# A change to a kernel

A Trainium2 kernel in Tile. Each change is traced through the code before it is run; then its result is given, and at the end why.

## The inputs

From the reference program:

~~~python
kernel_name = 'mk_conv_preact_d4_conv_nchw256_f1c7cb'
~~~

The reference program's inputs, by name, type and shape:

~~~text
x: float32 [4, 256, 56, 56]
L0_conv_reduce_w: float32 [64, 256]
L0_conv_reduce_b: float32 [64]
L0_conv_span_w: float32 [784, 64]
L0_conv_span_b: float32 [784]
L1_conv_w1: float32 [256, 256, 3, 3]
L1_conv_g1: float32 [256]
L1_conv_b1: float32 [256]
L1_conv_rm1: float32 [256]
L1_conv_rv1: float32 [256]
L1_conv_w2: float32 [256, 256, 3, 3]
L1_conv_g2: float32 [256]
L1_conv_b2: float32 [256]
L1_conv_rm2: float32 [256]
L1_conv_rv2: float32 [256]
L2_conv_w1: float32 [64, 256]
L2_conv_bn1_gamma: float32 [64]
L2_conv_bn1_beta: float32 [64]
L2_conv_bn1_mean: float32 [64]
L2_conv_bn1_var: float32 [64]
L2_conv_w2: float32 [784, 64]
L2_conv_b2: float32 [784]
L2_conv_bn2_gamma: float32 [256]
L2_conv_bn2_beta: float32 [256]
L2_conv_bn2_mean: float32 [256]
L2_conv_bn2_var: float32 [256]
L3_conv_W: float32 [256, 256]
L3_conv_b: float32 [256]
~~~

## The kernel

This version passes the check below. Parts that the changes do not touch are left out, as marked.

~~~python
from contextlib import ExitStack
import numpy as np
import concourse.bass as bass
import concourse.tile as tile
from concourse import mybir
from concourse._compat import with_exitstack
from concourse.masks import make_identity
F32 = mybir.dt.float32
AF = mybir.ActivationFunctionType
ALU = mybir.AluOpType
PSUM = bass.MemoryType.PSUM
DRAM = bass.MemoryType.DRAM
P = 128
B, C, H, W = 4, 256, 56, 56
NB = C // P
HW = H * W
PAD = 3
HP, WP = H + 2 * PAD, W + 2 * PAD
R = 64
G, GC = 16, 16
GB = P // GC
KK = 7
CR = 8
NCHUNK = H // CR
GN_EPS = 1e-5
BN_EPS = 1e-5
TY, TX = 3, 8
QY, QX = TY + KK - 1, TX + KK - 1
Q = QY * QX
NTY, NTX = -(-H // TY), W // TX
# ... lines 31 to 41 left out
WT, WPOS = W // 4, 6
CV_ROWS = 20
C1_ROWS = [(0, 20), (20, 38), (38, 56)]
C2_ROWS = [(0, 16), (16, 36), (36, 56)]
ST_ROWS = 4
(L1_G1, L1_B1, L1_M1, L1_V1, L1_G2, L1_B2, L1_M2, L1_V2, L2_G, L2_B, L2_M, L2_V, L3_B) = range(13)
(L0_RB, L2_G1, L2_B1, L2_M1, L2_V1) = range(5)
def run(g):
    for _ in g:
        pass
# ... lines 52 to 71 left out
):
    nc = tc.nc
    const = ctx.enter_context(tc.tile_pool(name="const", bufs=1))
    small = ctx.enter_context(tc.tile_pool(name="small", bufs=3))
# ... lines 76 to 113 left out
    bn = {}
    def batch_norms():
# ... lines 116 to 124 left out
        s1, t1 = bn_fold("bn1", by_channel, L1_G1, L1_B1, L1_M1, L1_V1, NB)
        s2, t2 = bn_fold("bn2", by_channel, L1_G2, L1_B2, L1_M2, L1_V2, NB)
# ... lines 127 to 133 left out
        bn.update(par=par_of, s1=s1, t1=t1, s2=s2, t2=t2, s3=s3, t3=t3, s4=s4_of, t4=t4)
    norm_sb = const.tile([P, 4, B, 2, NB], F32, name="norm_sb")
    norms = [[[norm_sb[:, i, b, k, :] for k in range(2)] for b in range(B)] for i in range(4)]
    def new_sums(n, pool, bufs=2):
        return pool.tile([P, n, 6], F32, name="st", bufs=bufs)
    def norm_steps(st, one_bank, layer, b, cb):
        rstd, shift = (t[:, cb : cb + 1] for t in norms[layer][b])
        mv = small.tile([P, 2], F32, name="mv")
        nc.vector.bn_aggr(mv, st)
        yield
        ps = one_bank()
        nc.tensor.matmul(ps[:, 0:1], gavg_sb, mv[:, 0:1], start=True, stop=True)
        yield
        gm = small.tile([P, 1], F32, name="gm")
        nc.vector.tensor_copy(gm, ps[:, 0:1])
        d = small.tile([P, 1], F32, name="d")
        nc.vector.tensor_sub(d, mv[:, 0:1], gm)
        nc.vector.tensor_mul(d, d, d)
        nc.vector.tensor_add(d, d, mv[:, 1:2])
        yield
        ps = one_bank()
        nc.tensor.matmul(ps[:, 0:1], gavg_sb, d, start=True, stop=True)
        yield
        rsqrt_eps(rstd, ps[:, 0:1], GN_EPS)
        yield
        nc.vector.scalar_tensor_tensor(shift, gm, -1.0, rstd, ALU.mult, ALU.mult)
        yield
    def mark():
        return len(nc.cur_bb.bb.instructions)
    def in_order(since):
        last = {}
        for i in nc.cur_bb.bb.instructions[since:]:
            if i.engine in last:
                tc.add_manual_dep(
                    i,
                    last[i.engine].name,
                    mybir.DependencyInfo(mybir.DependencyClass.NoSync, mybir.DependencyReason.DATA),
                    reason="program order",
                )
            last[i.engine] = i
    def field(t):
        return t[:, ZF : ZF + KK * QX].rearrange("p (y x) -> p y x", x=QX)[:, :, :KK]
    def involution_layer(layer, xin, xout, red, span, sb):
        with ExitStack() as es:
            wpool = es.enter_context(tc.tile_pool(name="iw", bufs=1))
            big = es.enter_context(tc.tile_pool(name="ibig", bufs=1))
            work = es.enter_context(tc.tile_pool(name="iwork", bufs=2))
            banks = es.enter_context(tc.tile_pool(name="banks", bufs=4, space=PSUM))
            def two_banks():
                return banks.tile([P, 2, 512], F32, name="ps")
            def one_bank():
                return two_banks()[:, 0, :]
            xs_of = {}
            def load(b, cb, parts=1):
                t = big.tile([P, HW], F32, name="xs", bufs=3)
                xs_of[b, cb] = t
                n = NCHUNK // parts
                for j in range(0, NCHUNK, n):
                    at = slice(j * CR * W, min(j + n, NCHUNK) * CR * W)
                    nc.sync.dma_start(t[:, at], xin[b][cb][:, at])
# ... lines 194 to 200 left out
            def make_tables(z_sb, zb_sb, span, sb, scratch, eng):
# ... lines 202 to 229 left out
                pair = two_banks()
# ... lines 231 to 246 left out
            def sums(b, cb):
# ... lines 248 to 252 left out
            sums_of = {}
            units = [(b, cb) for b in range(B) for cb in range(NB)]
            columns = [(b, cb, tx) for b, cb in units for tx in range(NTX)]
# ... lines 256 to 258 left out
            def next_strip():
# ... lines 260 to 262 left out
                rstd, shift = (t[:, cb : cb + 1] for t in norms[layer][b])
                st = strip_sb
                strips.append(st)
                lo, hi = max(0, tx * TX - PAD), min(W, tx * TX + TX + PAD)
                at = lo - (tx * TX - PAD)
# ... lines 268 to 280 left out
            def next_windows():
# ... lines 282 to 286 left out
                ps = two_banks().rearrange("p i n -> p (i n)")
# ... lines 288 to 291 left out
                for j in range(1, TY):
                    cut = TY * QX * j
                    at = window(j)
                    nc.sync.dma_start(xw[: Q - cut, at : at + n, :], xw[cut:Q, 0:n, :])
                    eng = nc.sync if layer == 2 or j == 1 else nc.gpsimd
                    eng.dma_start(xw[Q - cut : Q, at : at + n, :], xw[:cut, 1 : 1 + n, :])
            h_of = {}
            def bottleneck(b):
                rstd, shift = norms[layer][b]
# ... lines 301 to 307 left out
                ps = one_bank()
# ... lines 309 to 322 left out
                for j in range(NH):
                    rows = min(ROWS_H, H - j * ROWS_H)
                    ps = one_bank()
# ... lines 326 to 342 left out
            def tap_matrices(b, cb, hooks):
                hp = h_of[b]
                kt = big.tile([Q, GB, TP // PB, NT, PB], F32, name="kt")
                for n in range(GB // 2 * TP // PB):
                    gp, pb = divmod(n, TP // PB)
                    ps = two_banks()
# ... lines 349 to 360 left out
                    if n % 4 == 1:
                        for i in range(2):
                            for k in range(PB):
                                nc.scalar.activation(
# ... lines 365 to 367 left out
                                    bias=zb_sb[:, cb * GB + g0 + i, p0 + k : p0 + k + 1],
# ... lines 369 to 381 left out
            def apply(b, cb, kt, tx, xw):
                img = xs_of[b, cb].rearrange("p (h w) -> p h w", w=W)
                y0 = 0
                for ng, tys, nty, rows in O_PARTS:
                    pair = two_banks()
# ... lines 387 to 403 left out
                    part = un.rearrange("p (i n) -> p i n", i=nb)
# ... lines 405 to 433 left out
            def gx_tile():
                return work.tile([P, CR * W], F32, name="gx", bufs=3)
# ... lines 436 to 439 left out
                    xs_of[None] = big.tile([P, HW], F32, name="xs", bufs=3)
                return xs_of[None][:, at : at + n]
            def channel_mean(b, cb):
                xs = xs_of[b, cb]
                rstd, shift = norms[3][b]
                if cb == 0:
                    first_of[b] = small.tile([P, NB], F32, name="first")
# ... lines 447 to 460 left out
                ps = one_bank()
                pair = two_banks()
                for j in range(4):
                    at = slice(32 * j, 32 * j + 32)
                    nc.tensor.matmul(ps[at, 0:1], by[1], one, start=True, stop=True)
                for j in range(NCHUNK):
                    at = slice(32 * (j % 4), 32 * (j % 4) + 32)
                    nc.tensor.matmul(
                        pair[at, j // 4, : CR * W], by[0], xs[:, j * CR * W : (j + 1) * CR * W], start=True, stop=True
                    )
                add = small.tile([P, 1], F32, name="add")
                nc.vector.tensor_copy(add, ps[:, 0:1])
                for k in range(2):
                    n = min(4, NCHUNK - 4 * k)
                    ms = dead(b, cb, (2 * cb + k) * CR * W, CR * W)
                    nc.scalar.activation(
                        ms[: 32 * n], pair[: 32 * n, k, : CR * W], AF.Identity, bias=add[: 32 * n]
                    )
                    nc.sync.dma_start(m_dram[b][cb][4 * k : 4 * k + n], ms[0 : 32 * n : 32])
                nc.sync.dma_start(m2_of[cb], m_dram[b][cb].rearrange("j (r w) -> (j r) w", w=W))
                yield
            def gate_factors(b):
                w3_sb = [dead(b, 1, 4 * CR * W + ci * C, C) for ci in range(NB)]
                for ci in range(NB):
                    nc.sync.dma_start(w3_sb[ci], w3[ci * P : (ci + 1) * P])
                cf = small.tile([P, NB], F32, name="cf")
                cf_of[b] = cf
                yield
                for co in range(NB):
                    ps = one_bank()
                    for ci in range(NB):
                        nc.tensor.matmul(
                            ps[:, 0:1],
                            w3_sb[ci][:, co * P : (co + 1) * P],
                            first_of[b][:, ci : ci + 1],
                            start=(ci == 0),
                            stop=(ci == NB - 1),
                        )
                    nc.scalar.activation(
                        cf[:, co : co + 1], ps[:, 0:1], AF.Sigmoid, bias=cp[:, co, L3_B : L3_B + 1]
                    )
                yield
                ps = one_bank()
                for i in range(2):
                    at = slice(i * R, i * R + W)
                    for cb in range(NB):
                        nc.tensor.matmul(
                            ps[at, :H],
                            m2_of[cb],
                            cs_sb[:, i * H : (i + 1) * H],
# ... lines 511 to 513 left out
                yield
                for i in range(2):
                    at = slice(i * R, i * R + W)
                    nc.vector.tensor_copy(half[at], ps[at, :H])
                yield
                ps = one_bank()
                nc.tensor.matmul(ps[:H, :W], half, cs2_sb, start=True, stop=True)
                scale = small.tile([P, NB], F32, name="gscale")
                bias = small.tile([P, NB], F32, name="gbias")
                nc.vector.tensor_mul(scale, cf, norms[3][b][0])
                nc.vector.tensor_scalar_add(scale, scale, 1.0)
                nc.vector.tensor_mul(bias, cf, norms[3][b][1])
                gate_of[b] = scale, bias
                yield
                sf = small.tile([H, W], F32, name="sf", bufs=1)
                nc.vector.tensor_copy(sf, ps[:H, :W])
                nc.sync.dma_start(sf_dram[b].rearrange("j (r w) -> (j r) w", w=W), sf)
                yield
            sf_of, gate_of = {}, {}
            def gate_chunk(b, j, cb):
                rstd, shift = norms[3][b]
                at = slice(j * CR * W, (j + 1) * CR * W)
                if cb == 0:
                    sf_of[b] = work.tile([P, CR * W], F32, name="sfb", bufs=2)
                    nc.gpsimd.dma_start(sf_of[b], sf_dram[b][j : j + 1].to_broadcast([P, CR * W]))
                sf = sf_of[b]
                xs = gx_tile()
                nc.gpsimd.dma_start(xs, xout[b][cb][:, at])
                yield
                xn = work.tile([P, CR * W], F32, name="gn", bufs=1)
                nc.gpsimd.tensor_scalar(
                    xn, xs, rstd[:, cb : cb + 1], shift[:, cb : cb + 1], ALU.mult, ALU.add
                )
                scale, bias = (t[:, cb : cb + 1] for t in gate_of[b])
                nc.gpsimd.tensor_scalar(xs, xs, scale, bias, ALU.mult, ALU.add)
                nc.gpsimd.tensor_tensor(xn, xn, sf, ALU.mult)
                nc.gpsimd.tensor_tensor(xs, xs, xn, ALU.add)
                nc.gpsimd.dma_start(ov[b, cb][:, at], xs)
                yield
            def last_gates(b):
                rstd, shift = norms[3][b]
                for j in range(NCHUNK):
                    at = slice(j * CR * W, (j + 1) * CR * W)
                    sf = one_bank()[:, : CR * W]
# ... lines 558 to 566 left out
                    for cb in range(NB):
                        xs = xs_of[b, cb][:, at]
                        xn = gx_tile()
                        nc.scalar.activation(
                            xn, xs, AF.Identity, bias=shift[:, cb : cb + 1], scale=rstd[:, cb : cb + 1]
                        )
                        nc.vector.scalar_tensor_tensor(xn, sf, cf_of[b][:, cb : cb + 1], xn, ALU.add, ALU.mult)
                        eng = nc.vector if cb == 1 else nc.gpsimd
                        eng.tensor_tensor(xs, xs, xn, ALU.add)
                        (nc.sync if cb == 1 else nc.gpsimd).dma_start(ov[b, cb][:, at], xs)
            def step(g):
                return lambda: next(g, None)
            def place(hooks, g, at):
                for n in at:
                    hooks.setdefault(n, []).append(step(g))
            def norm_of(layer, b, cb, st):
                return norm_steps(st, one_bank, layer, b, cb)
            hooks0 = {}
            if layer == 0:
                for cb in range(NB):
                    run(sums(0, cb))
                    run(norm_of(0, 0, cb, sums_of[0, cb]))
                scratch = big.tile([P, HW], F32, name="xs", bufs=3)
                run(bottleneck(0))
                run(make_tables(z_sb, zb_sb, span, sb, scratch, nc.scalar))
                batch_norms()
                n0 = NB * KK * KK * GB + KK * KK + ZN
                z2 = scratch[:, n0 : n0 + G // 2 * ZN].rearrange("p (g z) -> p g z", g=G // 2)
                n0 += G // 2 * ZN
                zb2 = scratch[:Q, n0 : n0 + G * TP].rearrange("p (g t) -> p g t", g=G)
                tables2 = make_tables(z2, zb2, span2, sb2, scratch, nc.sync)
# ... lines 598 to 600 left out
                since = mark()
                place(hooks0, tables2, (3, 14, 21))
                hooks0.setdefault(22, []).append(save)
            else:
                since = mark()
                nc.scalar.dma_start(z_sb, z2_dram)
                nc.scalar.dma_start(zb_sb, zb2_dram)
                run(bottleneck(0))
            next_strip()
            for i in range(NXW):
                hooks0.setdefault(2 + 5 * i, []).extend((next_windows, next_strip))
            def last_column(sums):
                return lambda: sums(NTX - 1)
            def load_step(b, cb):
                return lambda: load(b, cb)
            chunks, begun = [], [0, 0]
            def advance(i):
                def go():
                    if begun[i] < len(chunks):
                        next(chunks[begun[i]], None)
# ... lines 621 to 624 left out
            for u, (b, cb) in enumerate(units):
                hooks = hooks0 if u == 0 else {}
                if prev is not None:
                    pb, pc, st, last_sums = prev
                    hooks.setdefault(1, []).append(last_column(last_sums))
                    place(hooks, norm_of(layer + 1, pb, pc, st), (2, 6, 7, 11, 12, 13))
                    if layer == 2:
                        place(hooks, channel_mean(pb, pc), (13, 17))
                        if pc == 1:
                            place(hooks, gate_factors(pb), (17, 24, 27, 28, 30, 31))
                    if layer == 2 and cb == 1 and b > 0:
                        for n in (16, 22, 28):
                            hooks.setdefault(n, []).extend((next_gate, next_load))
                if b + 1 < B:
                    n = (23 if u == 0 else 16) if layer == 0 else (26, 21)[cb]
                    hooks.setdefault(n, []).append(load_step(b + 1, cb))
                if layer == 0 and cb == 1 and b + 1 < B:
                    place(hooks, norm_of(0, b + 1, 0, sums_of[b + 1, 0]), (15, 19, 20, 24, 25, 26))
                kt = tap_matrices(b, cb, hooks)
                early = [[] for _ in range(NTX)]
                late = [[] for _ in range(NTX)]
                if b + 1 < B:
                    if layer == 0:
                        g = sums(b + 1, cb)
                        if cb == 0:
                            for tx in range(NTX):
                                late[tx].append(step(g))
                        else:
                            late[0] += [step(g)] * 4
                            late[1] += [step(g)] * 4
                            def norm_last():
                                yield from norm_of(0, b + 1, 1, sums_of[b + 1, 1])
                            g = norm_last()
                            late[1].append(step(g))
                            late[2] += [step(g)] * 2
                            late[3] += [step(g)] * 3
                            g = bottleneck(b + 1)
                            late[3].append(step(g))
                            late[4] += [step(g)] * 4
                            late[5] += [step(g)] * 3
                            early[6] += [step(g)] * 2
                    elif cb == 1:
                        g = bottleneck(b + 1)
                        late[0].append(step(g))
                        late[1] += [step(g)] * 2
                        for tx in range(2, 6):
                            late[tx].append(step(g))
                        early[6] += [step(g)] * 2
# ... lines 673 to 675 left out
                        late[1] += [next_load, next_load]
                    for tx in range(2, NTX) if cb == 0 else range(NTX - 1):
                        late[tx] += [next_gate, next_load]
                st = new_sums(NTX, work, 3)
                img = xs_of[b, cb].rearrange("p (h w) -> p h w", w=W)
                def column_sums(tx, st=st, img=img):
                    nc.vector.bn_stats(st[:, tx, :], img[:, :, tx * TX : (tx + 1) * TX])
                for tx in range(NTX):
                    for f in early[tx]:
                        f()
                    apply(b, cb, kt, tx, xws[u * NTX + tx])
                    next_windows()
                    next_strip()
                    if tx > 0:
                        column_sums(tx - 1)
                    for f in late[tx]:
                        f()
                if layer == 0 or b + 1 < B:
                    (nc.gpsimd if layer == 0 else nc.sync).dma_start(xout[b][cb], xs_of[b, cb])
                prev = b, cb, st, column_sums
            b, cb, st, last_sums = prev
            last_sums(NTX - 1)
            run(norm_of(layer + 1, b, cb, st))
            if layer == 2:
                factors = gate_factors(b)
                run(channel_mean(b, cb))
                for _ in range(4):
                    next(factors)
                last_gates(b)
            in_order(since)
    def conv_layer(xin, xout):
# ... lines 707 to 742 stand in the diff
            ph2 = wpool.tile([P, 4, NB, H + 2, WT + 1], F32, name="ph2")
            nc.gpsimd.memset(ph2[:, 0, :, :, 0:1], 0.0)
            nc.gpsimd.memset(ph2[:, 1, :, :, WT : WT + 1], 0.0)
# ... lines 746 to 902 stand in the diff
def _layout(inputs):
    f = {k: np.asarray(v) for k, v in inputs.items()}
    def span(w):
        w = w.reshape(NB, GB, KK * KK, R).transpose(0, 3, 2, 1)
        return w.reshape(NB * R, KK * KK, GB)
    def span_bias(b):
        return np.repeat(b.reshape(G, KK * KK), GC, axis=0)
    def conv(w):
        return w.transpose(1, 2, 3, 0).reshape(C, 9, C)
    cpar = [f[f"L1_conv_{n}"] for n in ("g1", "b1", "rm1", "rv1", "g2", "b2", "rm2", "rv2")]
    cpar += [f[f"L2_conv_bn2_{n}"] for n in ("gamma", "beta", "mean", "var")]
    cpar += [f["L3_conv_b"]]
    rpar = [f["L0_conv_reduce_b"]]
    rpar += [f[f"L2_conv_bn1_{n}"] for n in ("gamma", "beta", "mean", "var")]
    n = np.arange(H)
    angle = 2.0 * np.pi * ((n[:, None] * n[None, :]) % H) / H
    cos, sin = np.cos(angle), np.sin(angle)
    cs2 = np.zeros((P, W))
    cs2[:W] = cos
    cs2[R : R + W] = -sin
    arrays = {
        "x": f["x"],
        "red0": f["L0_conv_reduce_w"].T,
        "red2": f["L2_conv_w1"].T,
        "span0": span(f["L0_conv_span_w"]),
        "span2": span(f["L2_conv_w2"]),
        "sb0": span_bias(f["L0_conv_span_b"]),
        "sb2": span_bias(f["L2_conv_b2"]),
        "wc1": conv(f["L1_conv_w1"]),
        "wc2": conv(f["L1_conv_w2"]),
# ... lines 933 to 939 left out
    return {k: np.ascontiguousarray(v) for k, v in arrays.items()}
def kernel(**inputs):
    import concourse.bacc as _bacc
    from concourse.bass_utils import run_bass_kernel_spmd as _run
    nc = _bacc.Bacc("TRN2", target_bir_lowering=False, num_devices=1)
    arrays, args = {}, []
    for name, a in _layout(inputs).items():
        arrays[f"in_{name}_dram"] = a
        args.append(
            nc.dram_tensor(f"in_{name}_dram", a.shape, mybir.dt.from_np(a.dtype), kind="ExternalInput").ap()
        )
    args.append(nc.dram_tensor("out_0_dram", (B, C, H, W), F32, kind="ExternalOutput").ap())
# ... lines 952 to 955 left out
~~~

## The check

Each version is built for the chip and then run in the instruction-level simulator with its race detector on. The run must end, and the outputs must be finite and agree with the reference within bounds. A version can fail by a data race, a semaphore race, a deadlock, NaN or inf, wrong values, a read of memory that it has not written, or a refusal by the build. The simulator fills memory that was never written with NaN and refuses most reads of bytes that still belong to an earlier tile. Tile gives a tile its slot at its first write; tiles of one tag take their slots in the order in which the code first writes them, while other ready work may be reordered; a deadlock over slots is found when the kernel is built. The race detector takes semaphore waits and drains, with what follows from them, as order. Queue order serves between TensorE's matmuls and transposes, except in the row-tile case below; on another engine it does not order a compute instruction's write after an earlier compute instruction's read, whatever the distance. It also counts as data races, when nothing orders them, two engines on one PSUM bank and 32-partition quadrant, reads included; two matmuls from different row tiles of one tiling mode into one bank and quadrant; and two Pool instructions in which different Q7 cores both read or both write the same 16 partitions, the cores being counted from each operand's start partition. A wait on an engine's compute instruction covers its earlier compute instructions. Most reads of SBUF or PSUM bytes last written under another tensor's name are refused, padding included.

## Change 1, to the kernel above

~~~diff
--- before.py
+++ after.py
@@ -707,36 +707,43 @@
         with ExitStack() as es:
             wpool = es.enter_context(tc.tile_pool(name="cw", bufs=1))
             work = es.enter_context(tc.tile_pool(name="cwork", bufs=2))
-            mm_ps = es.enter_context(tc.tile_pool(name="cmm_ps", bufs=6, space=PSUM))
-            gn_ps = es.enter_context(tc.tile_pool(name="cgn_ps", bufs=2, space=PSUM))
+            mm_ps = es.enter_context(tc.tile_pool(name="cmm_ps", bufs=8, space=PSUM))
             def one_bank():
-                return gn_ps.tile([P, 512], F32, name="gn")
-            xb_of = {}
-            def load(b):
-                xb_of[b] = work.tile([P, NB, HW], F32, name="xb", bufs=1)
-                y0 = 0
-                for _, y1 in C1_ROWS:
-                    y1 = min(H, y1 + 1)
-                    for cb in range(NB):
-                        nc.sync.dma_start(xb_of[b][:, cb, y0 * W : y1 * W], xin[b][cb][:, y0 * W : y1 * W])
-                    y0 = y1
-            u_sb = [wpool.tile([P, NB, 3, WPOS, C], F32, name=f"u{i}_sb") for i in range(2)]
-            def weights(i):
-                u, wc = u_sb[i], (wc1, wc2)[i]
+                return mm_ps.tile([P, 512], F32, name="mm")
+            tt, stt = nc.vector.tensor_tensor, nc.vector.scalar_tensor_tensor
+            ptt = nc.gpsimd.tensor_tensor
+            u1_sb = wpool.tile([P, NB, 4, WPOS, C], F32, name="u1_sb")
+            u2_sb = wpool.tile([P, NB, 3, WPOS, C], F32, name="u2_sb")
+            def new_xr():
+                return work.tile([P, CV_ROWS * W], F32, name="xr")
+            def row_weights(u, wc):
+                ws = []
                 for ci in range(NB):
                     w = wc[ci * P : (ci + 1) * P].rearrange("c (y x) n -> c y x n", y=3)
-                    w1 = work.tile([P, 3, C], F32, name="w1")
-                    nc.scalar.dma_start(u[:, ci, :, 0, :], w[:, :, 0, :])
-                    nc.scalar.dma_start(u[:, ci, :, 5, :], w[:, :, 2, :])
+                    w1 = new_xr()[:, : 3 * C].rearrange("p (y n) -> p y n", y=3)
+                    nc.scalar.dma_start(u[:, ci, :3, 0, :], w[:, :, 0, :])
+                    nc.scalar.dma_start(u[:, ci, :3, 5, :], w[:, :, 2, :])
                     nc.scalar.dma_start(w1, w[:, :, 1, :])
-                    w0, w2 = u[:, ci, :, 0, :], u[:, ci, :, 5, :]
-                    u1, u2, u3, u4 = (u[:, ci, :, k, :] for k in range(1, 5))
-                    nc.vector.tensor_tensor(u2, w0, w2, ALU.add)
-                    nc.vector.tensor_tensor(u1, u2, w1, ALU.add)
-                    nc.vector.tensor_tensor(u2, u2, w1, ALU.subtract)
-                    nc.vector.scalar_tensor_tensor(u4, w2, 4.0, w0, ALU.mult, ALU.add)
-                    nc.vector.scalar_tensor_tensor(u3, w1, 2.0, u4, ALU.mult, ALU.add)
-                    nc.vector.scalar_tensor_tensor(u4, w1, -2.0, u4, ALU.mult, ALU.add)
+                    ws.append((w1, *(u[:, ci, :3, k, :] for k in range(WPOS))))
+                yield
+                for w1, w0, u1, u2, u3, u4, w2 in ws:
+                    tt(u2, w0, w2, ALU.add)
+                    tt(u1, u2, w1, ALU.add)
+                    tt(u2, u2, w1, ALU.subtract)
+                    yield
+                for w1, w0, u1, u2, u3, u4, w2 in ws:
+                    stt(u4, w2, 4.0, w0, ALU.mult, ALU.add)
+                    stt(u3, w1, 2.0, u4, ALU.mult, ALU.add)
+                    stt(u4, w1, -2.0, u4, ALU.mult, ALU.add)
+                    yield
+            def column_weights(ci, ks, eng):
+                at = slice(ks[0], ks[1] + 1, ks[1] - ks[0])
+                w0, w1, w2, w3_ = (u1_sb[:, ci, y, at, :] for y in range(4))
+                s = work.tile([P, 2 * NB, CV_ROWS // 2 * WT], F32, name="v2", bufs=5)
+                s = s.rearrange("p a n -> p (a n)")[:, : 2 * C].rearrange("p (k n) -> p k n", k=2)
+                eng.tensor_tensor(s, w0, w2, ALU.add)
+                eng.tensor_tensor(w3_, s, w1, ALU.subtract)
+                eng.tensor_tensor(w1, s, w1, ALU.add)
             ph1 = wpool.tile([P, 4, CV_ROWS + 2, WT + 1], F32, name="ph1")
             nc.gpsimd.memset(ph1[:, 0, :, 0:1], 0.0)
             nc.gpsimd.memset(ph1[:, 1, :, WT : WT + 1], 0.0)
@@ -746,157 +753,359 @@
             for j in range(4):
                 for y in (0, H + 1):
                     nc.gpsimd.memset(ph2[:, j, :, y, :], 0.0)
-            norm_of = {}
-            def norm(b):
+            scale_of = {}
+            def scales(b):
                 rstd, shift = norms[1][b]
-                shift2 = small.tile([P, NB], F32, name="shift2")
-                nc.vector.tensor_add(shift2, shift, bn["t2"])
-                norm_of[b] = rstd, shift, shift2
+                t = small.tile([P, 3, NB], F32, name="cscale")
+                nc.vector.tensor_add(t[:, 0, :], shift, bn["t2"])
+                nc.vector.reciprocal(t[:, 1, :], rstd)
+                nc.vector.tensor_mul(t[:, 1, :], t[:, 1, :], bn["s2"])
+                nc.vector.tensor_scalar_mul(t[:, 2, :], t[:, 1, :], 1.0 / 6)
+                scale_of[b] = t
+            s1_6 = wpool.tile([P, NB], F32, name="s1_6")
+            nc.vector.tensor_scalar_mul(s1_6, bn["s1"], 1.0 / 6)
+            n_chunks = 3 * B
+            xb_of, v_of, v2_of, xr_of = {}, {}, {}, {}
+            def rows1(i):
+                y0, y1 = C1_ROWS[i % 3]
+                return y0, y1, max(0, y0 - 1), min(H, y1 + 1)
+            def load(i, ci):
+                _, _, lo, hi = rows1(i)
+                xb = work.tile([P, (CV_ROWS + 2) * W], F32, name="xb", bufs=1)
+                xb_of[i, ci] = xb
+                nc.sync.dma_start(xb[:, : (hi - lo) * W], xin[i // 3][ci][:, lo * W : hi * W])
+            def load_residual(i, co):
+                y0, y1 = C2_ROWS[i % 3]
+                xr = new_xr()
+                xr_of[i, co] = xr
+                nc.sync.dma_start(xr[:, : (y1 - y0) * W], xin[i // 3][co][:, y0 * W : y1 * W])
+            def phases(i, ci):
+                y0, y1, lo, hi = rows1(i)
+                n, r0 = y1 - y0 + 2, lo - (y0 - 1)
+                rstd, shift = norms[1][i // 3]
+                if y0 == 0:
+                    nc.vector.memset(ph1[:, :, 0, :], 0.0)
+                if y1 == H:
+                    nc.vector.memset(ph1[:, :, n - 1, :], 0.0)
+                xr = xb_of[i, ci][:, : (hi - lo) * W].rearrange("p (r t j) -> p j r t", t=WT, j=4)
+                for j in range(4):
+                    q, t0 = (j + 1) % 4, (j + 1) // 4
+                    nc.scalar.activation(
+                        ph1[:, q, r0 : r0 + hi - lo, t0 : t0 + WT],
+                        xr[:, j],
+                        AF.Identity,
+                        bias=shift[:, ci : ci + 1],
+                        scale=rstd[:, ci : ci + 1],
+                    )
+                    yield
             def transform(v, ci, ph, n):
                 d = [ph[:, j, :, :WT] for j in range(4)] + [ph[:, j, :, 1:] for j in range(2)]
                 vs = [v[:, k, ci, : n * WT].rearrange("p (r t) -> p r t", t=WT) for k in range(WPOS)]
+                ptt(vs[0], d[0], d[2], ALU.subtract)
+                ptt(vs[5], d[5], d[3], ALU.subtract)
+                yield
                 tmp = [work.tile([P, CV_ROWS + 2, WT], F32, name=f"d{k}", bufs=1) for k in range(3)]
                 a, c, e = (t[:, :n] for t in tmp)
-                tt, stt = nc.vector.tensor_tensor, nc.vector.scalar_tensor_tensor
                 stt(a, d[2], -4.0, d[4], ALU.mult, ALU.add)
+                yield
                 stt(c, d[1], -4.0, d[3], ALU.mult, ALU.add)
+                yield
                 tt(vs[1], a, c, ALU.add)
+                yield
                 tt(vs[2], a, c, ALU.subtract)
+                yield
                 tt(c, d[4], d[2], ALU.subtract)
+                yield
                 tt(e, d[3], d[1], ALU.subtract)
+                yield
                 stt(vs[3], e, 2.0, c, ALU.mult, ALU.add)
+                yield
                 stt(vs[4], e, -2.0, c, ALU.mult, ALU.add)
-                tt(a, d[0], d[2], ALU.subtract)
-                stt(vs[0], c, 0.25, a, ALU.mult, ALU.add)
-                tt(a, d[5], d[3], ALU.subtract)
-                stt(vs[5], e, -4.0, a, ALU.mult, ALU.add)
-            def new_v():
-                return work.tile([P, WPOS, NB, (CV_ROWS + 2) * WT], F32, name="v")
-            def input1(b, i):
-                y0, y1 = C1_ROWS[i]
+                yield
+                stt(vs[0], c, 0.25, vs[0], ALU.mult, ALU.add)
+                yield
+                stt(vs[5], e, -4.0, vs[5], ALU.mult, ALU.add)
+                yield
+            def new_v(key):
+                v_of[key] = work.tile([P, WPOS, NB, (CV_ROWS + 2) * WT], F32, name="v")
+                return v_of[key]
+            def input1(i, ci):
+                y0, y1, _, _ = rows1(i)
                 n = y1 - y0 + 2
-                lo, hi = max(0, y0 - 1), min(H, y1 + 1)
-                rstd, shift, _ = norm_of[b]
-                v = new_v()
+                v = new_v((1, i)) if ci == 0 else v_of[1, i]
+                yield from transform(v, ci, ph1[:, :, :n, :], n)
+            def input2(i, ci):
+                y0, y1 = C2_ROWS[i % 3]
+                v = new_v((2, i)) if ci == 0 else v_of[2, i]
+                yield from transform(v, ci, ph2[:, :, ci, y0 : y1 + 2, :], y1 - y0 + 2)
+            def columns(i, k):
+                y0, y1, _, _ = rows1(i)
+                m = (y1 - y0) // 2
+                v = v_of[1, i][:, k]
+                top, bottom = (
+                    v[:, :, r * WT : (r + 2 * m) * WT].rearrange("p c (r e t) -> p c e r t", e=2, t=WT) for r in (0, 2)
+                )
+                d = [top[:, :, 0], top[:, :, 1], bottom[:, :, 0], bottom[:, :, 1]]
+                for pair in (((1, 2, ALU.add), (2, 1, ALU.subtract)), ((0, 2, ALU.subtract), (1, 3, ALU.subtract))):
+                    t = work.tile([P, 2 * NB, CV_ROWS // 2 * WT], F32, name="v2", bufs=5)
+                    v2_of.setdefault((i, k), []).append(t)
+                    for e, (p, q, op) in enumerate(pair):
+                        o = t[:, e * NB : (e + 1) * NB, : m * WT].rearrange("p c (r t) -> p c r t", t=WT)
+                        ptt(o, d[p], d[q], op)
+            def y_tile(k):
+                return work.tile([P, NB * CV_ROWS * WT], F32, name=f"y{k}", bufs=1)
+            KS = (1, 2, 3, 4, 0, 5)
+            def run_all(items, n):
+                for _ in range(min(n, len(items))):
+                    items.pop(0)()
+            def conv1(i, after, tail):
+                y0, y1, _, _ = rows1(i)
+                n = y1 - y0
+                m = n // 2 * WT
+                mi = {k: y_tile(t) for k, t in ((1, 0), (2, 1), (3, 2), (4, 3), (0, 4), (5, 5))}
+                mi = {k: t[:, : NB * n * WT] for k, t in mi.items()}
+                a, b = (y_tile(t)[:, : NB * n * WT] for t in (6, 7))
+                for s, k in enumerate(KS):
+                    (va, vb) = v2_of[i, k]
+                    banks = []
+                    for v2, e, y in ((va, 0, 1), (va, 1, 3), (vb, 0, 0), (vb, 1, 2)):
+                        ps = one_bank()
+                        banks.append(ps[:, : NB * m])
+                        for co in range(NB):
+                            for ci in range(NB):
+                                nc.tensor.matmul(
+                                    ps[:, co * m : (co + 1) * m],
+                                    u1_sb[:, ci, y, k, co * P : (co + 1) * P],
+                                    v2[:, e * NB + ci, :m],
+                                    start=(ci == 0),
+                                    stop=(ci == NB - 1),
+                                )
+                    m1, m2, m0, m3 = banks
+                    h = work.tile([P, NB * CV_ROWS // 2 * WT], F32, name="h")[:, : NB * m]
+                    nc.scalar.copy(h, m1)
+                    o = mi[k].rearrange("p (r e t) -> p e r t", e=2, t=WT)
+                    by_row_ = lambda t: t.rearrange("p (r t) -> p r t", t=WT)
+                    tt(o[:, 0], by_row_(h), by_row_(m2), ALU.add)
+                    tt(h, h, m2, ALU.subtract)
+                    run_all(after[2 * s], 99)
+                    stt(o[:, 0], o[:, 0], 0.5, by_row_(m0), ALU.mult, ALU.add)
+                    stt(o[:, 1], by_row_(h), 0.5, by_row_(m3), ALU.mult, ALU.subtract)
+                    if s + 2 < WPOS:
+                        columns(i, KS[s + 2])
+                    if s == 1:
+                        ptt(a, mi[1], mi[2], ALU.add)
+                    if s == 2:
+                        tt(mi[1], mi[2], mi[1], ALU.subtract)
+                    if s == 3:
+                        ptt(b, mi[3], mi[4], ALU.add)
+                    if s == 4:
+                        tt(mi[3], mi[3], mi[4], ALU.subtract)
+                        stt(mi[0], a, -1.0 / 6, mi[0], ALU.mult, ALU.add)
+                        stt(mi[0], b, 1.0 / 24, mi[0], ALU.mult, ALU.add)
+                        ptt(b, b, a, ALU.subtract)
+                    run_all(after[2 * s + 1], 99)
+                def outputs(*js):
+                    for j in js:
+                        y = (mi[0], mi[3], b, mi[5])[j].rearrange("p (c r t) -> p c r t", c=NB, t=WT)
+                        s1 = s1_6 if j in (1, 2) else bn["s1"]
+                        q, t0 = (j + 1) % 4, (j + 1) // 4
+                        for co in range(NB):
+                            nc.scalar.activation(
+                                ph2[:, q, co, y0 + 1 : y1 + 1, t0 : t0 + WT],
+                                y[:, co],
+                                AF.Relu,
+                                bias=bn["t1"][:, co : co + 1],
+                                scale=s1[:, co : co + 1],
+                            )
+                def first():
+                    stt(mi[5], mi[1], 1.0 / 6, mi[5], ALU.mult, ALU.add)
+                    outputs(0)
+                def second():
+                    stt(mi[5], mi[3], 1.0 / 3, mi[5], ALU.mult, ALU.add)
+                    stt(mi[3], mi[3], 0.5, mi[1], ALU.mult, ALU.add)
+                    outputs(2, 3)
+                tail += [first, second, lambda: outputs(1)]
+            def conv2(i, after, sums, tail):
+                y0, y1 = C2_ROWS[i % 3]
+                n = y1 - y0
+                m = n * WT
+                bb = i // 3
+                rstd, sc = norms[1][bb][0], scale_of[bb]
+                v = v_of[2, i]
+                tiles = {k: y_tile(t) for k, t in (("q", 1), ("p", 0), ("t", 3), ("r", 2), ("y0", 4), ("y3", 5))}
+                for co in range(NB):
+                    x = xr_of[i, co][:, : n * W]
+                    q, p, t, r, ya, yd = (
+                        tiles[k][:, co * m : (co + 1) * m] for k in ("q", "p", "t", "r", "y0", "y3")
+                    )
+                    xj = x.rearrange("p (r t j) -> p j r t", t=WT, j=4)
+                    def residual(y, j, x=xj, co=co):
+                        s = sc[:, 2 if j in (1, 2) else 1, co : co + 1]
+                        y = y.rearrange("p (r t) -> p r t", t=WT)
+                        stt(y, y, s, x[:, j], ALU.mult, ALU.add)
+                    res = work.tile([P, CV_ROWS * W], F32, name="res", bufs=1)[:, : n * W]
+                    rj = res.rearrange("p (r t j) -> p j r t", t=WT, j=4)
+                    def rectified(y, j, rj=rj, co=co):
+                        nc.scalar.activation(
+                            rj[:, j],
+                            y.rearrange("p (r t) -> p r t", t=WT),
+                            AF.Relu,
+                            bias=sc[:, 0, co : co + 1],
+                            scale=rstd[:, co : co + 1],
+                        )
+                    for s, k in enumerate(KS):
+                        ps = one_bank()[:, :m]
+                        j = 0
+                        for ci in range(NB):
+                            for dy in range(3):
+                                nc.tensor.matmul(
+                                    ps,
+                                    u2_sb[:, ci, dy, k, co * P : (co + 1) * P],
+                                    v[:, k, ci, dy * WT : dy * WT + m],
+                                    start=(j == 0),
+                                    stop=(j == NB * 3 - 1),
+                                )
+                                j += 1
+                        if s == 0:
+                            nc.scalar.copy(q, ps)
+                        elif s == 1:
+                            tt(p, q, ps, ALU.add)
+                            tt(q, ps, q, ALU.subtract)
+                        elif s == 2:
+                            nc.scalar.copy(t, ps)
+                        elif s == 3:
+                            tt(r, t, ps, ALU.add)
+                            tt(t, t, ps, ALU.subtract)
+                        elif s == 4:
+                            stt(ya, p, -1.0 / 6, ps, ALU.mult, ALU.add)
+                            stt(ya, r, 1.0 / 24, ya, ALU.mult, ALU.add)
+                            residual(ya, 0)
+                            rectified(ya, 0)
+                            tt(r, r, p, ALU.subtract)
+                            residual(r, 2)
+                            rectified(r, 2)
+                        else:
+                            stt(yd, q, 1.0 / 6, ps, ALU.mult, ALU.add)
+                            stt(yd, t, 1.0 / 3, yd, ALU.mult, ALU.add)
+                            residual(yd, 3)
+                            rectified(yd, 3)
+                            stt(t, t, 0.5, q, ALU.mult, ALU.add)
+                            residual(t, 1)
+                            rectified(t, 1)
+                        run_all(after[WPOS * co + s], 99)
+                    def finish(x=x, res=res, co=co):
+                        ptt(x, x, res, ALU.add)
+                        nc.gpsimd.dma_start(xout[bb][co][:, y0 * W : y1 * W], x)
+                    def stats(ks, x=x, co=co):
+                        for k in ks:
+                            at = (k * ST_ROWS - y0) * W
+                            nc.vector.bn_stats(sums[co][:, k, :], x[:, at : at + ST_ROWS * W])
+                    ks = list(range(y0 // ST_ROWS, y1 // ST_ROWS))
+                    rest = [finish, lambda f=stats, ks=ks: f(ks[:2]), lambda f=stats, ks=ks: f(ks[2:])]
+                    if co == 0:
+                        for at, f in zip((6, 9, 10), rest):
+                            after[at].append(f)
+                    else:
+                        tail += rest
+            def step(g):
+                return lambda: next(g, None)
+            def place(after, g, at):
+                for k in at:
+                    after[k].append(step(g))
+            order = [(1, 0)]
+            for i in range(1, n_chunks):
+                order += [(1, i), (2, i - 1)]
+            order.append((2, n_chunks - 1))
+            sums_of = {}
+            load(0, 0)
+            weights1, weights2 = row_weights(u1_sb, wc1), row_weights(u2_sb, wc2)
+            next(weights1)
+            run(phases(0, 0))
+            load(0, 1)
+            run(input1(0, 0))
+            next(weights1)
+            column_weights(0, (1, 2), nc.gpsimd)
+            run(phases(0, 1))
+            load(1, 0)
+            run(input1(0, 1))
+            next(weights1)
+            column_weights(1, (1, 2), nc.gpsimd)
+            scales(0)
+            for k in KS[:2]:
+                columns(0, k)
+            run(weights1)
+            for ks, eng in (((3, 4), nc.vector), ((0, 5), nc.gpsimd)):
                 for ci in range(NB):
-                    if y0 == 0:
-                        nc.gpsimd.memset(ph1[:, :, 0, :], 0.0)
-                    if y1 == H:
-                        nc.gpsimd.memset(ph1[:, :, n - 1, :], 0.0)
-                    xr = xb_of[b][:, ci, lo * W : hi * W].rearrange("p (r t j) -> p j r t", t=WT, j=4)
-                    r0 = lo - (y0 - 1)
-                    for j in range(4):
-                        q, t0 = (j + 1) % 4, (j + 1) // 4
-                        nc.scalar.activation(
-                            ph1[:, q, r0 : r0 + hi - lo, t0 : t0 + WT],
-                            xr[:, j],
-                            AF.Identity,
-                            bias=shift[:, ci : ci + 1],
-                            scale=rstd[:, ci : ci + 1],
-                        )
-                    transform(v, ci, ph1[:, :, :n, :], n)
-                return v
-            def input2(i):
-                y0, y1 = C2_ROWS[i]
-                v = new_v()
-                for ci in range(NB):
-                    transform(v, ci, ph2[:, :, ci, y0 : y1 + 2, :], y1 - y0 + 2)
-                return v
-            def products(v, u, co, n):
-                ms = {}
-                for k in (1, 2, 3, 4, 0, 5):
-                    ps = mm_ps.tile([P, 512], F32, name="mm")
-                    i = 0
-                    for ci in range(NB):
-                        for dy in range(3):
-                            nc.tensor.matmul(
-                                ps[:, : n * WT],
-                                u[:, ci, dy, k, co * P : (co + 1) * P],
-                                v[:, k, ci, dy * WT : (dy + n) * WT],
-                                start=(i == 0),
-                                stop=(i == NB * 3 - 1),
-                            )
-                            i += 1
-                    ms[k] = ps[:, : n * WT]
-                tmp = [work.tile([P, CV_ROWS * WT], F32, name=f"y{k}") for k in range(6)]
-                p, q, r, t, y0, y3 = (x[:, : n * WT] for x in tmp)
-                tt, stt = nc.vector.tensor_tensor, nc.vector.scalar_tensor_tensor
-                nc.scalar.mul(q, ms[1], -1.0 / 6)
-                stt(p, ms[2], -1.0 / 6, q, ALU.mult, ALU.add)
-                stt(q, ms[2], 1.0 / 6, q, ALU.mult, ALU.add)
-                nc.scalar.mul(t, ms[3], 1.0 / 24)
-                stt(r, ms[4], 1.0 / 24, t, ALU.mult, ALU.add)
-                stt(t, ms[4], -1.0 / 24, t, ALU.mult, ALU.add)
-                tt(y0, ms[0], p, ALU.add)
-                tt(y0, y0, r, ALU.add)
-                stt(y3, t, 8.0, q, ALU.mult, ALU.add)
-                tt(y3, y3, ms[5], ALU.add)
-                stt(q, t, 2.0, q, ALU.mult, ALU.add)
-                stt(p, r, 4.0, p, ALU.mult, ALU.add)
-                return [y.rearrange("p (r t) -> p r t", t=WT) for y in (y0, q, p, y3)]
-            def conv1(v, i):
-                y0, y1 = C1_ROWS[i]
-                for co in range(NB):
-                    ys = products(v, u_sb[0], co, y1 - y0)
-                    for j in range(4):
-                        q, t0 = (j + 1) % 4, (j + 1) // 4
-                        nc.scalar.activation(
-                            ph2[:, q, co, y0 + 1 : y1 + 1, t0 : t0 + WT],
-                            ys[j],
-                            AF.Relu,
-                            bias=bn["t1"][:, co : co + 1],
-                            scale=bn["s1"][:, co : co + 1],
-                        )
-            def conv2(b, v, i, sums):
-                y0, y1 = C2_ROWS[i]
-                n = (y1 - y0) * W
-                rstd, _, shift2 = norm_of[b]
-                for co in range(NB):
-                    xr = work.tile([P, CV_ROWS * W], F32, name="xr", bufs=3)
-                    xs = xr[:, :n]
-                    nc.sync.dma_start(xs, xin[b][co][:, y0 * W : y1 * W])
-                    res = work.tile([P, CV_ROWS * W], F32, name="res", bufs=1)
-                    nc.scalar.activation(
-                        res[:, :n], xs, AF.Identity, bias=shift2[:, co : co + 1], scale=rstd[:, co : co + 1]
-                    )
-                    ys = products(v, u_sb[1], co, y1 - y0)
-                    rj = res[:, :n].rearrange("p (r t j) -> p j r t", t=WT, j=4)
-                    for j in range(4):
-                        nc.vector.scalar_tensor_tensor(
-                            rj[:, j], ys[j], bn["s2"][:, co : co + 1], rj[:, j], ALU.mult, ALU.add
-                        )
-                    nc.vector.scalar_tensor_tensor(xs, res[:, :n], 0.0, xs, ALU.max, ALU.add)
-                    for k in range(y0 // ST_ROWS, y1 // ST_ROWS):
-                        at = (k * ST_ROWS - y0) * W
-                        nc.vector.bn_stats(sums[co][:, k, :], xs[:, at : at + ST_ROWS * W])
-                    nc.gpsimd.dma_start(xout[b][co][:, y0 * W : y1 * W], xs)
-            load(0)
-            norm(0)
-            v = input1(0, 0)
-            weights(0)
-            for b in range(B):
-                for i in range(3):
-                    nv = input1(b, i + 1) if i < 2 else None
-                    if i == 2:
-                        nv = input2(0)
-                    if i == 2 and b + 1 < B:
-                        load(b + 1)
-                    conv1(v, i)
-                    v = nv
-                    if b == 0 and i == 0:
-                        weights(1)
-                sums = [new_sums(H // ST_ROWS, work) for _ in range(NB)]
-                for i in range(3):
-                    if i < 2:
-                        nv = input2(i + 1)
-                        if i == 1 and b + 1 < B:
-                            norm(b + 1)
-                    elif b + 1 < B:
-                        nv = input1(b + 1, 0)
-                    conv2(b, v, i, sums)
-                    v = nv
-                for co in range(NB):
-                    run(norm_steps(sums[co], one_bank, 2, b, co))
+                    column_weights(ci, ks, eng)
+            run(phases(1, 0))
+            load(1, 1)
+            next(weights2)
+            since = mark()
+            tail1, tail2 = [], []
+            for s, (conv, i) in enumerate(order):
+                after = [[] for _ in range(12)]
+                nxt = order[s + 1] if s + 1 < len(order) else None
+                if conv == 1:
+                    if tail2:
+                        after[0].append(tail2.pop(0))
+                        if i == 1:
+                            pass
+                    if nxt is not None and nxt[0] == 2:
+                        j = nxt[1]
+                        place(after, input2(j, 0), (0, 0, 0, 1, 1, 2, 2, 3, 3, 4, 4))
+                        place(after, input2(j, 1), (4, 5, 5, 5, 6, 6, 7, 7, 8, 8, 9))
+                        if j == 0:
+                            place(after, weights2, (5, 7, 9, 11, 11))
+                        if i + 1 < n_chunks:
+                            g = phases(i + 1, 0)
+                            place(after, g, (6, 7, 8, 9, 9))
+                            after[9].append(lambda i=i: load(i + 1, 1))
+                    else:
+                        j = nxt[1]
+                        place(after, input1(j, 0), (0, 0, 0, 1, 1, 2, 2, 3, 3, 4, 4))
+                        g = phases(j, 1)
+                        place(after, g, (5, 5, 5, 5, 5))
+                        after[5].append(lambda j=j: load(j + 1, 0))
+                        place(after, input1(j, 1), (6, 6, 7, 7, 8, 8, 8, 9, 9, 9, 9))
+                        for k in range(2):
+                            after[10].append(lambda j=j, k=k: columns(j, KS[k]))
+                    conv1(i, after, tail1)
+                else:
+                    if i % 3 == 0:
+                        sums_of[i // 3] = [new_sums(H // ST_ROWS, work) for _ in range(NB)]
+                    for k, f in enumerate(tail1):
+                        after[k].append(f)
+                    tail1 = []
+                    for k, f in enumerate(tail2):
+                        after[1 + k].append(f)
+                    tail2 = []
+                    load_residual(i, 0)
+                    if nxt is not None and nxt[0] == 1:
+                        j = nxt[1]
+                        place(after, input1(j, 0), (1, 2, 2, 2, 3, 3, 3, 3, 3, 4, 4))
+                        place(after, phases(j, 1), (4, 4, 5, 5, 5))
+                        if j + 1 < n_chunks:
+                            after[5].append(lambda j=j: load(j + 1, 0))
+                        place(after, input1(j, 1), (6, 6, 6, 7, 7, 7, 8, 8, 8, 9, 9))
+                        for k in range(2):
+                            after[9 + k].append(lambda j=j, k=k: columns(j, KS[k]))
+                    elif nxt is not None:
+                        j = nxt[1]
+                        place(after, input2(j, 0), (3, 4, 4, 4, 5, 5, 5, 5, 5, 6, 6))
+                        place(after, input2(j, 1), (6, 7, 7, 7, 8, 8, 8, 9, 9, 10, 10))
+                    after[2].append(lambda i=i: load_residual(i, 1))
+                    if i % 3 == 2 and i + 1 < n_chunks:
+                        after[8].append(lambda i=i: scales(i // 3 + 1))
+                    if i % 3 == 0 and i > 0:
+                        for co in range(NB):
+                            g = norm_steps(sums_of[i // 3 - 1][co], one_bank, 2, i // 3 - 1, co)
+                            place(after, g, [4 + co, 5 + co, 6 + co, 7 + co, 8 + co, 9 + co])
+                    conv2(i, after, sums_of[i // 3], tail2)
+            for f in tail2:
+                f()
+            for co in range(NB):
+                run(norm_steps(sums_of[B - 1][co], one_bank, 2, B - 1, co))
+            in_order(since)
     involution_layer(0, src[0], src[1], red0, span0, sb0)
     conv_layer(src[1], src[2])
     involution_layer(2, src[2], src[3], red2, span2, sb2)
~~~

### Trace

1. The diff, hunk by hunk.
 - Hunk 1: one PSUM pool `cmm_ps`, `bufs=8`, tag `mm`, replaces 6+2. The weights become `u1_sb` (four row taps) and `u2_sb` (three). `row_weights` and `column_weights` borrow tags `xr` and `v2`.
 - Hunk 2, helpers: `scales`, `s1_6`, `load` with tag `xb` (`bufs=1`), `load_residual` with tag `xr`, and generators `phases`, `transform`, `input1`, `input2`. `columns` uses tag `v2` (`bufs=5`), and `y_tile` uses tags `y0`..`y7` (`bufs=1`).
 - Hunk 2, convolutions: `conv1` defers three closures into `tail1`. `conv2` defers three into `tail2`.
 - Hunk 2, driver: the `order` list, the `after` slots, and at the end `in_order(since)`.

2. Space. Old bytes per partition: u 73728, w1 6144, xb 25088, v 29568, d 3696, y 13440, xr 13440, res 4480, ph1 5280, ph2 27840, st 672, in all 203376. New: 49152+36864+5280+27840 = 119136 for weights and phases. Then xr 8960, v2 11200, xb 4928, d 3696, v 29568, y 17920, h 2240, res 4480 and st 672 bring it to 202800, plus a small `s1_6`. The pools shrink, so space closes.

3. PSUM. `[P, 512]` F32 is 2048 bytes, one bank, and eight slots fill the eight banks. `conv1` holds four banks per k, each with NB*m columns: m = 10*14 = 140 gives 280 of 512. The two `co` groups in a bank run one after the other on disjoint columns. The PSUM page says that a `first_mm` clears bits and not data, so the finished group keeps its sums. Closed.

4. Engine legality. `ptt` runs on Pool and touches `v2`, `ph1`/`ph2`, `v`, `mi[1]` to `mi[4]`, `a`, `b`, `x` and `res`, all SBUF. Products in PSUM are read by `tt`, `stt` and `nc.scalar.copy`; `tt(h, h, m2, ...)` and `tt(p, q, ps, ...)` have one PSUM input each, within the one-PSUM-input rule of the Trainium skill's PSUM page. Legal.

5. `v2` slots. Before the loop, `column_weights` makes four tiles that die at once, at two `eng` choices; `columns(0, 1)` and `columns(0, 2)` make four that stay live until their matmuls. The two later pairs of `column_weights` take the fifth slot in turn: each `s` is released after its third operation. In `conv1`, `columns(i, KS[s + 2])` comes after the k=KS[s] matmuls, releasing two slots for two. The counts balance.

6. The order of stages. `order` starts as [(1,0)], then the loop adds (1,1),(2,0),(1,2),(2,1), and so on. So `conv1` of chunk 0 is followed directly by `conv1` of chunk 1, with no `conv2` between. Every later `conv1` is followed by a `conv2`.

7. What happens to `tail1` there? `conv1(0)` ends with `tail += [first, second, lambda: outputs(1)]`, so `tail1` holds three closures. At s=1 the branch `conv == 1` issues deferred closures only under `if tail2:`, which holds `after[0].append(tail2.pop(0))` and `if i == 1: pass`. `tail2` is empty then, and nothing reads `tail1` in this branch. Only the `else` branch has `for k, f in enumerate(tail1): after[k].append(f)`. So `conv1(1)` appends three more, and `conv2(0)` places six closures at after[0]..after[5]. Chunk 0's `first` is issued only inside `conv2(0)`.

8. Does that collide with slots? `mi` maps 1→y0, 2→y1, 3→y2, 4→y3, 0→y4, 5→y5, and `y_tile` has `bufs=1`. In `conv1(1)` at s=0, k=1, a new y0 tile gets its first write from `tt(o[:, 0], by_row_(h), by_row_(m2), ALU.add)` on Vector. It needs the slot of chunk 0's `mi[1]`. That tile still has readers: `first` has `stt(mi[5], mi[1], 1.0 / 6, mi[5], ...)`, and `second` reads `mi[1]` too. Both are traced later, in `conv2(0)`. The release of chunk 0's y0 depends on all its accessors, so it comes after those reads.

9. Can the scheduler move the reads ahead of the write? The closures touch only chunk 0's tiles, so data alone might permit it. But `since = mark()` stands before the stage loop and `in_order(since)` after it: each instruction gets an edge to its predecessor on the same engine. Both the write and the `first` read are Vector instructions, write earlier in program order. So the y0 write waits for the release, the release waits for the read, and the read is ordered behind the write. This is a cycle, fixed by the trace and independent of timing.

10. A second place of the same kind. In a `conv2`, `p` is the y0 tile and is first written at s=1, before `run_all(after[WPOS * co + s], 99)` reaches after[1]. For chunks with a regular tail, `second` sits in after[1] and reads `mi[1]`, the earlier y0. That is the same Vector-order cycle, met later.

11. A further consequence. `conv1(1)` places `input2(0, 0)` in its slots, reading `ph2` rows 0 to 17. Rows 1 onward of chunk 0 are written by `outputs`, which run only in `conv2(0)`. Apart from the memsets, those rows would be unwritten when read. This would be met only by a run, after the build.

12. Weighing. The slot cycle of step 8 is certain on every schedule and is found while the kernel is built, ahead of the unwritten `ph2` read. The forecast is a deadlock over the `y0` slot between `conv1(1)` and the deferred closures of chunk 0.

Verdict before the run: it deadlocks (chance of passing: 3 in 100).

### Result

The version deadlocked.

~~~text
DeadlockException: Deadlock detected!
Tile xb_8535 (needed by I-8536, InstDMACopy from kernel.py::776) is waiting for a slot of tag 'xb' (without tag= or offset=, a tile's tag is its name) of pool 'cwork' (bufs=1); all of that tag's slots are held by xb_8203.
Tile y0_8321 (needed by I-8351, InstTensorTensor from kernel.py::888) is waiting for a slot of tag 'y0' (without tag= or offset=, a tile's tag is its name) of pool 'cwork' (bufs=1); all of that tag's slots are held by y0_8077.
Tile h_8428 (needed by I-8429, InstTensorCopy from kernel.py::885) is waiting for a slot of tag 'h' (without tag= or offset=, a tile's tag is its name) of pool 'cwork' (bufs=2); all of that tag's slots are held by h_8349, h_8391.
Tile mm_8418 (needed by I-8419, InstMatmult from kernel.py::876) is waiting for a slot of tag 'mm' (without tag= or offset=, a tile's tag is its name) of pool 'cmm_ps' (bufs=8); all of that tag's slots are held by mm_8334, mm_8339, mm_8344, mm_8376, mm_8381, mm_8386, mm_8408, mm_8413.
If the tiles on a line above must be live at the same time, raise bufs= for their tag or give some of them another tag.
  line 1161, in kernel: with tile.TileContext(nc) as tc:
~~~

## Trying a fix

Steps 7 to 9: y0_8321, needed by I-8351, waits on y0_8077, whose `tail1` readers are queued behind it; the xb, h and mm lines follow from that. Step 10 repeats it at `p`. The repair must issue chunk 0's tail before `conv1(1)` and give `p` a finished slot.

~~~diff
--- before.py
+++ after.py
@@ -933,5 +933,5 @@
                 rstd, sc = norms[1][bb][0], scale_of[bb]
                 v = v_of[2, i]
-                tiles = {k: y_tile(t) for k, t in (("q", 1), ("p", 0), ("t", 3), ("r", 2), ("y0", 4), ("y3", 5))}
+                tiles = {k: y_tile(t) for k, t in (("q", 1), ("p", 6), ("t", 3), ("r", 2), ("y0", 4), ("y3", 5))}
                 for co in range(NB):
                     x = xr_of[i, co][:, : n * W]
@@ -1047,8 +1047,9 @@
                 nxt = order[s + 1] if s + 1 < len(order) else None
                 if conv == 1:
+                    for f in tail1:
+                        f()
+                    tail1 = []
                     if tail2:
                         after[0].append(tail2.pop(0))
-                        if i == 1:
-                            pass
                     if nxt is not None and nxt[0] == 2:
                         j = nxt[1]
~~~

Chunk 0's tail now precedes every y write of `conv1(1)` and the `ph2` reads of `input2(0, 0)`. In `conv2`, `p` takes y6, whose last reader is `ptt(b, b, a, ...)`, so `second` may stay in after[1]. All y tags have one size, so space is unchanged. The recounted xb, v, v2, xr, res and st slots close. The remaining risk is a value or race fault that the deadlock hid. Chance of passing: 86 in 100.

The patched version passed the check.

The pass confirms that the build orders all instructions and that values and races hold in the check (not run on a chip). The patch cures the cycle at both places; neither hunk ran alone, so the need for `p` on y6 is argued, not proven. It gives up spreading chunk 0's tail over other work. In `conv2(11)`, `load_residual(11, 1)` is still traced before the old tile's last statistics; that closes no cycle.

## Why change 1 failed

With one slot, a tile's first write waits for every access of the tile before it; `in_order(since)` makes trace order binding on each engine. So a deferred read on the engine of that write, as here on Vector, has to be traced before the write. Both rules come from the code and the settled behaviour of Tile. Before the change nothing was deferred: `products` and the activations of `conv1` ran in one piece, and the y tags had two slots.

On a chip. The build stops while the instructions are being ordered, so no program exists and nothing reaches a chip.

The trace in hindsight. The forecast was right, by the true cause. Steps 7 to 9 decided it. Step 5 miscounts: "`column_weights` makes four tiles that die at once" should be two calls before `columns(0, k)` and four in the loop after it, six in all. The message shows no wait on tag `v2`. In step 9, "The closures touch only chunk 0's tiles" is too wide: `outputs` also writes the shared `ph2`. The Vector reads of `mi[1]` that close the cycle do touch only chunk 0's y tiles, so the cycle stands.

Step 10's second cycle and step 11's read of `ph2` were not run by themselves. The patched version has neither: `p` takes y6, and chunk 0's `outputs` are traced before `input2(0, 0)`. Step 2's byte totals recount correctly. No deciding step rested on left-out lines.

To carry over. When work is deferred into closures and engine order is pinned, walk the stage list for two like stages in a row, and within each stage find for each tag the first write that needs the old tile's slot: the next one with `bufs=1`; with `bufs=n`, the first for which no other slot of that tag can come free. A deferred access of the old tile closes a cycle if it is traced after that write on the same engine, or if it otherwise has to wait for that write. An access that does not wait for it may be traced later, as the last statistics in `conv2(11)` are.
